# Setup-phase semaphores split by purpose, with two layout constants tidied

A Trainium2 kernel in raw Bass, reviewed for correctness before it was run.

## The reference

~~~python
import numpy as np
import jax
import jax.numpy as jnp
def _softmax(x, axis=-1):
    return jax.nn.softmax(x, axis=axis)
def _gelu(x):
    return jax.nn.gelu(x, approximate=True)
def _silu(x):
    return jax.nn.silu(x)
def _sigmoid(x):
    return jax.nn.sigmoid(x)
def _layernorm(x, axis=-1, eps=1e-5):
    m = jnp.mean(x, axis=axis, keepdims=True)
    v = jnp.var(x, axis=axis, keepdims=True)
    return (x - m) / jnp.sqrt(v + eps)
def _scatter_add(tgt, idx, src, axis=0):
    return tgt.at[idx].add(src)
def _segment_sum(src, seg, n):
    return jax.ops.segment_sum(src, seg, n)
kernel_name = 'mk_conv_seq_d1_conv_nchw32_0fd8ea'
def setup_inputs(seed: int = 0):
    np.random.seed(seed)
    _w = jnp.asarray
    def _rec_inputs():
        import jax
        import jax.numpy as jnp
        _gk = jax.random.key(seed)
        x = -7.109e-05 + 0.9999 * jax.random.normal(jax.random.fold_in(_gk, 1), (8, 32, 512, 512), jnp.float32)
        return x
    x = _rec_inputs()
    def _L0_conv_setup():
        import jax, jax.numpy as jnp
        import numpy as np
        from jax import lax
        B, CIN, COUT, H, W, K, KS = (8, 32, 32, 512, 512, 4, 3)
        EPS = 1e-05
        key = jax.random.key(seed)
        ks = jax.random.split(key, 4)
        x = jax.random.normal(ks[0], (B, CIN, H, W), jnp.float32)
        kernels = jax.random.normal(ks[1], (K, COUT, CIN, KS, KS), jnp.float32) * 0.05
        w_att = jax.random.normal(ks[2], (K, CIN), jnp.float32) * 0.1
        b_att = jax.random.normal(ks[3], (K,), jnp.float32) * 0.01
        gamma = jnp.ones((COUT,), jnp.float32)
        beta = jnp.zeros((COUT,), jnp.float32)
        return {'x': x, 'kernels': kernels, 'w_att': w_att, 'b_att': b_att, 'gamma': gamma, 'beta': beta}
    _L0_conv_all = _L0_conv_setup()
    _L0_conv_in = {k: v for k, v in _L0_conv_all.items() if k in ('kernels', 'w_att', 'b_att', 'gamma', 'beta', )}
    del _L0_conv_all
    return {
        "x": x,
        "L0_conv_kernels": _L0_conv_in["kernels"],
        "L0_conv_w_att": _L0_conv_in["w_att"],
        "L0_conv_b_att": _L0_conv_in["b_att"],
        "L0_conv_gamma": _L0_conv_in["gamma"],
        "L0_conv_beta": _L0_conv_in["beta"],
    }
def reference(x, L0_conv_kernels, L0_conv_w_att, L0_conv_b_att, L0_conv_gamma, L0_conv_beta):
    import jax
    import jax.numpy as jnp
    def _L0_conv_ref(x, kernels, w_att, b_att, gamma, beta):
        import jax, jax.numpy as jnp
        import numpy as np
        from jax import lax
        B, CIN, COUT, H, W, K, KS = (8, 32, 32, 512, 512, 4, 3)
        EPS = 1e-05
        pooled = x.mean(axis=(2, 3))
        att = jax.nn.softmax(pooled @ w_att.T + b_att, axis=1)
        k_comb = jnp.einsum('bk,koiuv->boiuv', att, kernels)
        def conv_one(xi, wi):
            return lax.conv_general_dilated(xi[None], wi, window_strides=(1, 1), padding='SAME', dimension_numbers=('NCHW', 'OIHW', 'NCHW'))[0]
        out = jax.vmap(conv_one)(x, k_comb)
        mean = out.mean(axis=(0, 2, 3))
        var = out.var(axis=(0, 2, 3))
        scale = (gamma * lax.rsqrt(var + EPS))[None, :, None, None]
        out = (out - mean[None, :, None, None]) * scale + beta[None, :, None, None]
        return jnp.maximum(out, 0.0)
    def _gn(v, G=16, eps=1e-5):
        B_, C_, H_, W_ = v.shape
        g = v.reshape(B_, G, C_ // G, H_, W_)
        m = jnp.mean(g, axis=(2, 3, 4), keepdims=True)
        s = jnp.var(g, axis=(2, 3, 4), keepdims=True)
        return ((g - m) / jnp.sqrt(s + eps)).reshape(v.shape)
    def _ln_c(v, eps=1e-6):
        m = jnp.mean(v, axis=1, keepdims=True)
        s = jnp.var(v, axis=1, keepdims=True)
        return (v - m) / jnp.sqrt(s + eps)
    def _ln_t(v, eps=1e-5):
        m = jnp.mean(v, axis=-1, keepdims=True)
        s = jnp.var(v, axis=-1, keepdims=True)
        return (v - m) / jnp.sqrt(s + eps)
    def _to_tokens(v):
        B_, C_, H_, W_ = v.shape
        return v.reshape(B_, C_, H_ * W_).transpose(0, 2, 1)
    def _from_tokens(t, like):
        B_, C_, H_, W_ = like.shape
        return t.transpose(0, 2, 1).reshape(B_, C_, H_, W_)
    x = _L0_conv_ref(x, L0_conv_kernels, L0_conv_w_att, L0_conv_b_att, L0_conv_gamma, L0_conv_beta)
    return x
_drawn_inputs = setup_inputs
def setup_inputs(seed=0):
    import zlib
    import numpy as np
    out = dict(_drawn_inputs(seed))
    spreads = {'L0_conv_gamma': (1.0, 0.2), 'L0_conv_beta': (0.0, 0.1)}
    factors = {'L0_conv_w_att': 56.985, 'L0_conv_b_att': 4.224}
    for name, (base, spread) in spreads.items():
        noise = np.random.default_rng([zlib.crc32(name.encode()), seed]).standard_normal(out[name].shape)
        drawn = base * np.exp(spread * noise) if base else spread * noise
        out[name] = jnp.asarray(drawn.astype(out[name].dtype))
    for name, factor in factors.items():
        out[name] = (out[name] * factor).astype(out[name].dtype)
    return out
~~~

## The kernel before

This version passed the check below.

~~~python
from contextlib import ExitStack
import concourse.bass as bass
from concourse import mybir
ALU = mybir.AluOpType
ACT = mybir.ActivationFunctionType
AX_X = mybir.AxisListType.X
F32 = mybir.dt.float32
F32R = mybir.dt.float32r
P = 128
EPS = 1e-5
def dynamic_conv_batchnorm_relu(
    nc: bass.Bass,
    x: bass.AP,
    kernels: bass.AP,
    w_att: bass.AP,
    b_att: bass.AP,
    gamma: bass.AP,
    beta: bass.AP,
    out: bass.AP,
):
    B, CI, H, W = x.shape
    K, CO, _, KS, _ = kernels.shape
    assert (CI, CO, KS) == (32, 32, 3) and K * CO == P
    TAPS = KS + 1
    X = W // 2
    WIN = 8
    TILES = H // (2 * WIN)
    LOADED = WIN // 2 + 1
    PAIRS = 2
    G = P // CI
    ROW = 2 * (X + 3)
    ODD = X + 3
    FLAT = H * W // P
    BANK = 512
    CHUNKS = TILES * 4
    PIXELS = B * H * W
    RING_OUT = 4
    RING_IN = 8
    assert TILES % 2 == 0 and CI == TILES
    with ExitStack() as ctx:
        def sb(name, shape, dt=F32):
            return ctx.enter_context(nc.sbuf_tensor(name, shape, dt))
        def sem(name):
            return ctx.enter_context(nc.semaphore(name))
        PITCH = CO * 2 * WIN * W + 1024
        raws = [nc.dram_tensor(f"raw_conv{i}", [B // 2 * TILES, PITCH], F32, kind="Internal").ap() for i in range(2)]
        arena = sb("arena", [P, 4, FLAT])
        raw_tile = arena[:, 0:2, :].rearrange("p s (w c) -> p s w c", w=WIN)
        norm_tile = arena[:, :, :].rearrange("p s (j r c f) -> p s f r j c", j=2, r=2, f=2)
        x_tile = sb("x_tile", [P, 2, LOADED, W])
        ahead = sb("ahead", [P, RING_IN - 1, FLAT])
        read_tile = [ahead[:, i, :] for i in range(RING_IN - 1)]
        read_tile += [x_tile[:, 0, :, :].rearrange("p v x -> p (v x)")[:, 0:FLAT]]
        head = sb("head", [P, 2, WIN + 1, ROW], F32R)
        rest = sb("rest", [P, 2, WIN + 1, ROW], F32R)
        w_head = sb("w_head", [P, TAPS, P], F32R)
        w_rest = sb("w_rest", [P, TAPS, P], F32R)
        w_sum = sb("w_sum", [P, TAPS * P])
        w_each = sb("w_each", [P, K, TAPS, CO, 2, 2])
        k_raw = ahead[:, 0, 0:CI * KS * KS].rearrange("p (i u v) -> p i u v", i=CI, u=KS)
        k_rows = ahead[:, 1, 0:2 * KS * P].rearrange("p (r v g i) -> p r v g i", r=2, v=KS, g=G)
        ident = ahead[:, 2, 0:P]
        ones = sb("ones", [P, P])
        same_channel = sb("same_channel", [P, CO, G])
        zeros = sb("zeros", [CI, W])
        sums = sb("sums", [P, CI])
        pooled = sb("pooled", [P, CI])
        watt = sb("watt", [P, K, CI])
        batt = sb("batt", [P, K])
        prod = sb("prod", [P, K, CI])
        logit = sb("logit", [P, K])
        small = sb("small", [P, 4])
        expo = sb("expo", [P, K])
        att = sb("att", [P, K])
        stats = sb("stats", [P, CHUNKS, 6])
        triples = sb("triples", [P, B, 3])
        count = sb("count", [P, 1])
        sample_mv = sb("sample_mv", [P, 2])
        total = sb("total", [P, 2])
        own = sb("own", [P, 4])
        by_channel = sb("by_channel", [P, 8, CO])
        gam = sb("gam", [P, CO])
        bet = sb("bet", [P, CO])
        scale = sb("scale", [P, CO])
        shift = sb("shift", [P, CO])
        ps = ctx.enter_context(nc.psum_tensor("ps", [P, 8, BANK], F32))
        params_loaded = sem("params_loaded")
        kernels_loaded = sem("kernels_loaded")
        first_loaded = [sem(f"first_loaded{i}") for i in range(4)]
        x_loaded = [sem(f"x_loaded{i}") for i in range(2)]
        pool_loaded = [sem(f"pool_loaded{i}") for i in range(2)]
        raw_written = [sem(f"raw_written{i}") for i in range(2)]
        read_loaded = [sem(f"read_loaded{i}") for i in range(RING_IN)]
        out_written = [sem(f"out_written{i}") for i in range(RING_OUT)]
        pool_summed = sem("pool_summed")
        zeros_set = sem("zeros_set")
        consts_set = sem("consts_set")
        sel_cleared = sem("sel_cleared")
        k_rows_set = sem("k_rows_set")
        taps_turned = sem("taps_turned")
        w_each_done = sem("w_each_done")
        pool_total = sem("pool_total")
        pool_total_read = sem("pool_total_read")
        logits_ready = sem("logits_ready")
        exp_ready = sem("exp_ready")
        w_sum_chain = sem("w_sum_chain")
        w_head_ready = sem("w_head_ready")
        w_rest_ready = sem("w_rest_ready")
        att_chain = sem("att_chain")
        head_ready = sem("head_ready")
        rest_ready = sem("rest_ready")
        odd_head_low_ready = sem("odd_head_low_ready")
        odd_head_up_ready = sem("odd_head_up_ready")
        odd_rest_ready = sem("odd_rest_ready")
        pair_done = sem("pair_done")
        raw_copied = sem("raw_copied")
        stats_done = sem("stats_done")
        aggr_done = sem("aggr_done")
        fin_chain = sem("fin_chain")
        mean_ready = sem("mean_ready")
        var_ready = sem("var_ready")
        dev_ready = sem("dev_ready")
        meansum_ready = sem("meansum_ready")
        varsum_ready = sem("varsum_ready")
        sqrt_ready = sem("sqrt_ready")
        scale_ready = sem("scale_ready")
        normalised = sem("normalised")
        ATT_STEPS = 4
        W_SUM_STEPS = 2 + K
        def tiles_of_sample(eng, b, step):
            step(b, 0, 0)
            step(b, 1, 1)
            with eng.Fori(1, TILES // 2 - 1) as j:
                step(b, 2 * j, 0)
                step(b, 2 * j + 1, 1)
            step(b, TILES - 2, 0)
            step(b, TILES - 1, 1)
        def all_samples(eng, sample):
            sample(0, 0)
            with eng.Fori(1, B // 2) as b:
                sample(b, 0)
            with eng.Fori(B // 2, B - 1) as b:
                sample(b, 1)
            sample(B - 1, 1)
        def fixed(v):
            return isinstance(v, int)
        def pooled_beside(t, slot):
            if fixed(t) and t < 2:
                return [(2 * t, 0), (2 * t + 1, 1)]
            if fixed(t) and t >= TILES - 2:
                return []
            return [(t + 2, slot)]
        block = ctx.enter_context(nc.Block())
        @block.sync
        def _(sp):
            sp.dma_start(k_raw[:, :, :, :], kernels.rearrange("k o i u v -> (k o) i u v")).then_inc(kernels_loaded, 16)
            def load_channel(b, c, slot, signal):
                src = x[bass.ds(b, 1), bass.ds(c, 1), :, :].rearrange("b c (p h) w -> (b c p) (h w)", p=P)
                sp.dma_start(arena[:, slot, :], src).then_inc(signal, 16)
            for c in range(4):
                load_channel(0, c, c, first_loaded[c])
            sp.dma_start(watt[:, :, :], w_att.partition_broadcast(P)).then_inc(params_loaded, 16)
            sp.dma_start(batt[:, :], b_att.partition_broadcast(P)).then_inc(params_loaded, 16)
            sp.dma_start(gam[:, :], gamma.partition_broadcast(P)).then_inc(params_loaded, 16)
            sp.dma_start(bet[:, :], beta.partition_broadcast(P)).then_inc(params_loaded, 16)
            def load_x(b, t, slot):
                top, bottom = fixed(t) and t == 0, fixed(t) and t == TILES - 1
                for g in range(G):
                    cuts = [(0, LOADED if g < 2 else LOADED - 1)]
                    if bottom and g == 1:
                        cuts = [(0, LOADED - 1), (LOADED - 1, LOADED)]
                    if not bottom and g == 0:
                        cuts = [(0, 1), (1, LOADED)]
                    for v0, v1 in cuts:
                        dst = x_tile[g * CI:(g + 1) * CI, slot, v0:v1, :]
                        if (top and g == 0 and v0 == 0) or (bottom and g == 1 and v0 == LOADED - 1):
                            src = zeros[:, :].unsqueeze(1)
                        else:
                            at = 2 * WIN * t + 4 * v0 - (4 if g == 0 else 0)
                            src = x[bass.ds(b, 1), :, bass.ds(at, 4 * (v1 - v0)), :]
                            src = src.rearrange("b c (v o) x -> (b c) v o x", o=4)[:, :, (g - 1) % 4, :]
                        sp.dma_start(dst, src).then_inc(x_loaded[slot], 16)
            with sp.Fori(1, CI // 4) as u:
                for s in range(4):
                    sp.wait_ge(pool_summed, 4 * u + s - 3)
                    load_channel(0, 4 * u + s, s, first_loaded[s])
            def tile(b, t, slot, channels):
                n = TILES * b + t
                if fixed(n) and n == 0:
                    sp.wait_ge(zeros_set, 2)
                if not fixed(n) or n >= 2:
                    sp.wait_ge(rest_ready, n - 1)
                load_x(b, t, slot)
                if fixed(b) and b == B - 1:
                    return
                for c, s in channels:
                    sp.wait_ge(pool_summed, CI * (b + 1) + c - 1)
                    load_channel(b + 1, c, 2 + s, pool_loaded[s])
            def sample(b, i):
                tile(b, 0, 0, [])
                tile(b, 1, 1, [(0, 0), (1, 1)])
                tile(b, 2, 0, [(2, 0), (3, 1)])
                with sp.Fori(1, TILES // 2 - 2) as j:
                    tile(b, 2 * j + 1, 1, [(2 * j + 2, 0)])
                    tile(b, 2 * j + 2, 0, [(2 * j + 3, 1)])
                tile(b, TILES - 3, 1, [(CI - 2, 0)])
                tile(b, TILES - 2, 0, [(CI - 1, 1)])
                tile(b, TILES - 1, 1, [])
            all_samples(sp, sample)
            def read(b, c, slot, i):
                tiles = raws[i][bass.ds(TILES * (b - i * B // 2), TILES), 0:PITCH - 1024]
                tiles = tiles.rearrange("t (o q w x) -> t o q w x", o=CO, q=G, w=WIN)
                for jb in range(G):
                    src = tiles[:, bass.ds(c, 1), :, 2 * jb:2 * jb + 2, :].rearrange("t o q j x -> (t o) q (j x)")
                    dst = read_tile[slot][jb:P:G, :].rearrange("p (q x) -> p q x", q=G)
                    sp.dma_start(dst, src).then_inc(read_loaded[slot], 16)
            def write(b, c, slot):
                dst = out[bass.ds(b, 1), bass.ds(c, 1), :, :].rearrange("b c (p r) x -> (b c p) (r x)", p=P)
                slot = slot % RING_OUT
                sp.dma_start(dst, arena[:, slot, :]).then_inc(out_written[slot], 16)
            for s in range(2):
                sp.wait_ge(raw_written[s], 16 * TILES // 2)
            for s in range(RING_IN):
                if s == RING_IN - 1:
                    sp.wait_ge(rest_ready, B * TILES)
                read(0, s, s, 0)
            for s in range(2):
                sp.wait_ge(raw_written[s], 16 * B * TILES // 2)
            def ring(b, u, next_b, next_u, i):
                for s in range(RING_IN):
                    sp.wait_ge(normalised, 2 * (CO * b + RING_IN * u + s) + 2)
                    if next_b is not None:
                        read(next_b, RING_IN * next_u + s, s, i)
                    write(b, RING_IN * u + s, s)
            def channels(b, i):
                with sp.Fori(0, CO // RING_IN - 1) as u:
                    ring(b, u, b, u + 1, i)
            LAST_U = CO // RING_IN - 1
            for i in range(2):
                with sp.Fori(i * B // 2, (i + 1) * B // 2 - 1) as b:
                    channels(b, i)
                    ring(b, LAST_U, b + 1, 0, i)
                b = (i + 1) * B // 2 - 1
                channels(b, i)
                if i == 0:
                    ring(b, LAST_U, b + 1, 0, 1)
                else:
                    ring(b, LAST_U, None, None, 1)
            for s in range(RING_OUT):
                sp.wait_ge(out_written[s], 16 * B * CO // RING_OUT)
        @block.gpsimd
        def _(pool):
            nc.gpsimd.memset(zeros[:, :], 0.0).then_inc(zeros_set, 1)
            nc.gpsimd.memset(x_tile[2 * CI:P, :, LOADED - 1, :], 0.0).then_inc(zeros_set, 1)
            pool.wait_ge(zeros_set, 2)
            nc.gpsimd.memset(ident[:, :], 0.0).then_inc(sel_cleared, 1)
            nc.gpsimd.memset(same_channel[:, :, :], 0.0).then_inc(sel_cleared, 1)
            nc.gpsimd.memset(ones[:, :], 1.0).then_inc(consts_set, 1)
            pool.wait_ge(sel_cleared, 2)
            nc.gpsimd.affine_select(out=ident[:, :], in_=ident[:, :], compare_op=ALU.not_equal, fill=1.0,
                                    base=0, pattern=[[-1, P]], channel_multiplier=1).then_inc(consts_set, 1)
            for off in range(G):
                pool.wait_ge(sel_cleared, 2 + off)
                nc.gpsimd.affine_select(out=same_channel[:, :, :], in_=same_channel[:, :, :],
                                        compare_op=ALU.not_equal, fill=1.0 / G, base=-off,
                                        pattern=[[-G, CO], [0, G]],
                                        channel_multiplier=1).then_inc(sel_cleared, 1)
        def split_view(t, slot):
            return t[:, slot, 0:WIN + 1:2, :].rearrange("p w (f c) -> p w f c", f=2)[:, :, :, 0:X]
        def x_view(slot):
            return x_tile[:, slot, :, :].rearrange("p w (c f) -> p w f c", f=2)
        def upper_of_odd(t, slot):
            return t[2 * CI:P, slot, 1:WIN:2, :], t[0:2 * CI, slot, 2:WIN + 1:2, :].bitcast(F32)
        def lower_of_odd(t, slot):
            return t[0:2 * CI, slot, 1:WIN:2, :], t[2 * CI:P, slot, 0:WIN:2, :].bitcast(F32)
        @block.scalar
        def _(act):
            def sum_channel(c, slot):
                nc.scalar.activation(arena[:, slot, :], arena[:, slot, :], ACT.Copy,
                                     accum_out=sums[:, bass.ds(c, 1)]).then_inc(pool_summed, 1)
            def sum_next(b, c, s):
                act.wait_ge(pool_loaded[s], 8 * (CI * (b - 1) + c - s) + 16)
                sum_channel(c, 2 + s)
            def exponentials(b):
                act.wait_ge(logits_ready, b + 1)
                nc.scalar.activation(expo[:, :], logit[:, :], ACT.Exp, bias=small[:, 0:1],
                                     accum_out=small[:, 1:2]).then_inc(exp_ready, 1)
            def split_head(b, t, slot):
                act.wait_ge(x_loaded[slot], 40 * (TILES * b + t - slot) + 80)
                nc.scalar.activation(split_view(head, slot), x_view(slot), ACT.Copy).then_inc(head_ready, 1)
            def split_w_head(b):
                act.wait_ge(w_sum_chain, W_SUM_STEPS * (b + 1))
                if not fixed(b) or b > 0:
                    act.wait_ge(pair_done, PAIRS * TILES * b)
                nc.scalar.activation(w_head[:, :, :].rearrange("p s m -> p (s m)"), w_sum[:, :],
                                     ACT.Copy).then_inc(w_head_ready, 1)
            def copy_head(n, slot):
                act.wait_ge(head_ready, n + 1)
                to, of = lower_of_odd(head, slot)
                nc.scalar.activation(to, of, ACT.Copy).then_inc(odd_head_low_ready, 1)
            def copy_pair(n, half, slot):
                act.wait_ge(pair_done, PAIRS * n + half + 1)
                bank = 4 * slot + 2 * half
                nc.scalar.activation(raw_tile[:, slot, 4 * half:4 * half + 4, :].rearrange("p w c -> p (w c)"),
                                     ps[:, bank:bank + 2, :].rearrange("p a n -> p (a n)"),
                                     ACT.Copy).then_inc(raw_copied, 1)
            def write_raw(n, slot, i):
                act.wait_ge(raw_copied, PAIRS * n + PAIRS)
                dst = raws[i][bass.ds(n - i * B // 2 * TILES, 1), 0:PITCH - 1024].rearrange("n (p x) -> (n p) x", p=P)
                act.dma_start(dst, raw_tile[:, slot, :, :].rearrange("p w x -> p (w x)")).then_inc(raw_written[slot], 16)
            with act.Fori(0, CI // 4) as u:
                for s in range(4):
                    act.wait_ge(first_loaded[s], 16 * u + 16)
                    sum_channel(4 * u + s, s)
            exponentials(0)
            act.wait_ge(zeros_set, 2)
            split_head(0, 0, 0)
            split_w_head(0)
            copy_head(0, 0)
            def step(b, t, slot, i):
                n = TILES * b + t
                other = 1 - slot
                if not (fixed(t) and t == 0):
                    copy_pair(n - 1, 1, other)
                    write_raw(n - 1, other, i)
                last = fixed(n) and n == B * TILES - 1
                if not last:
                    if fixed(t) and t == TILES - 1:
                        split_head(b + 1, 0, other)
                    else:
                        split_head(b, t + 1, other)
                    copy_head(n + 1, other)
                pool_next(b, t, slot)
                if not fixed(n) or n >= 2:
                    act.wait_ge(raw_written[slot], 8 * (n - slot))
                    act.wait_ge(stats_done, PAIRS * n - 2)
                copy_pair(n, 0, slot)
                if fixed(t) and t == TILES - 1:
                    if not (fixed(b) and b == B - 1):
                        split_w_head(b + 1)
                    copy_pair(n, 1, slot)
                    write_raw(n, slot, i)
            def pool_next(b, t, slot):
                if fixed(b) and b == B - 1:
                    return
                if fixed(t) and t == 0:
                    act.wait_ge(pool_total, b + 1)
                for c, s in pooled_beside(t, slot):
                    sum_next(b + 1, c, s)
                if fixed(t) and t == TILES - 2:
                    exponentials(b + 1)
            all_samples(act, lambda b, i: tiles_of_sample(act, b, lambda b, t, slot: step(b, t, slot, i)))
            act.wait_ge(varsum_ready, 1)
            nc.scalar.activation(by_channel[:, 2, :], by_channel[:, 1, :], ACT.Sqrt).then_inc(sqrt_ready, 1)
            act.wait_ge(scale_ready, 1)
            def normalise(b, u, first=False):
                for s in range(RING_IN):
                    act.wait_ge(read_loaded[s], 64 * (CO // RING_IN * b + u) + 64)
                    so = s % RING_OUT
                    if not first or s >= RING_OUT:
                        act.wait_ge(out_written[so], 16 * (CO // RING_OUT * b + RING_IN // RING_OUT * u + s // RING_OUT))
                    elif s < 2:
                        act.wait_ge(raw_written[s], 16 * B * TILES // 2)
                    c = bass.ds(RING_IN * u + s, 1)
                    source = read_tile[s].rearrange("p (r f j x) -> p f r j x", r=2, f=2, j=2)
                    for f in range(2):
                        nc.scalar.activation(norm_tile[:, so, f, :, :, :], source[:, f, :, :, :], ACT.Relu,
                                             bias=shift[:, c], scale=scale[:, c]).then_inc(normalised, 1)
            normalise(0, 0, first=True)
            with act.Fori(1, CO // RING_IN) as u:
                normalise(0, u)
            with act.Fori(1, B) as b:
                with act.Fori(0, CO // RING_IN) as u:
                    normalise(b, u)
        @block.vector
        def _(dve):
            for t in (head, rest):
                pads = t[:, :, :, :].rearrange("p s w (f c) -> p (s w) f c", f=2)[:, :, :, X:]
                nc.vector.memset(pads.bitcast(F32), 0.0).then_inc(k_rows_set, 1)
            nc.vector.memset(w_each[:, :, :, :, :, :], 0.0).then_inc(k_rows_set, 1)
            nc.vector.memset(k_rows[:, :, :, :, :], 0.0).then_inc(k_rows_set, 1)
            nc.vector.memset(triples[:, :, :], float(H * W // G)).then_inc(k_rows_set, 1)
            dve.wait_ge(kernels_loaded, 16)
            dve.wait_ge(k_rows_set, 4)
            for ro in range(2):
                nc.vector.tensor_copy(k_rows[:, ro, :, ro:ro + KS, :],
                                      k_raw[:, :, :, :].rearrange("p i u v -> p v u i")).then_inc(k_rows_set, 1)
            dve.wait_ge(taps_turned, 1)
            for ro in range(2):
                for dx in range(KS):
                    i = ro * KS + dx
                    turned = ps[:, i // 4, (i % 4) * P:(i % 4 + 1) * P].rearrange("p (k o) -> p k o", k=K)
                    for f in range(2):
                        last = nc.vector.tensor_copy(w_each[:, :, dx + f, :, ro, f], turned)
            last.then_inc(w_each_done, 1)
            def attention(b):
                k0 = ATT_STEPS * b
                dve.wait_ge(pool_total, b + 1)
                nc.vector.tensor_scalar(pooled[:, :], ps[:, 3, 0:CI], 1.0 / (H * W), None,
                                        ALU.mult).then_inc(pool_total_read, 1)
                dve.wait_ge(pool_total_read, b + 1)
                nc.vector.tensor_tensor(prod[:, :, :], watt[:, :, :],
                                        pooled[:, :].unsqueeze(1).to_broadcast([P, K, CI]),
                                        ALU.mult).then_inc(att_chain, 1)
                dve.wait_ge(att_chain, k0 + 1)
                nc.vector.tensor_reduce(logit[:, :], prod[:, :, :], AX_X, ALU.add).then_inc(att_chain, 1)
                dve.wait_ge(att_chain, k0 + 2)
                nc.vector.tensor_tensor(logit[:, :], logit[:, :], batt[:, :], ALU.add).then_inc(att_chain, 1)
                dve.wait_ge(att_chain, k0 + 3)
                nc.vector.tensor_reduce(small[:, 2:3], logit[:, :], AX_X, ALU.max).then_inc(att_chain, 1)
                dve.wait_ge(att_chain, k0 + 4)
                nc.vector.tensor_scalar(small[:, 0:1], small[:, 2:3], -1.0, None, ALU.mult).then_inc(logits_ready, 1)
            def combine(b):
                k0 = W_SUM_STEPS * b
                dve.wait_ge(exp_ready, b + 1)
                nc.vector.reciprocal(small[:, 3:4], small[:, 1:2]).then_inc(w_sum_chain, 1)
                dve.wait_ge(w_sum_chain, k0 + 1)
                nc.vector.tensor_scalar(att[:, :], expo[:, :], small[:, 3:4], None, ALU.mult).then_inc(w_sum_chain, 1)
                for k in range(K):
                    one = w_each[:, k, :, :, :, :].rearrange("p s o r f -> p (s o r f)")
                    dve.wait_ge(w_sum_chain, k0 + 2 + k)
                    if k == 0:
                        last = nc.vector.tensor_scalar(w_sum[:, :], one, att[:, 0:1], None, ALU.mult)
                    else:
                        last = nc.vector.scalar_tensor_tensor(out=w_sum[:, :], in0=one, scalar=att[:, k:k + 1],
                                                              in1=w_sum[:, :], op0=ALU.mult, op1=ALU.add)
                    last.then_inc(w_sum_chain, 1)
            def split_w_rest(b):
                dve.wait_ge(w_head_ready, b + 1)
                nc.vector.tensor_tensor(w_rest[:, :, :].rearrange("p s m -> p (s m)"), w_sum[:, :],
                                        w_head[:, :, :].rearrange("p s m -> p (s m)").bitcast(F32),
                                        ALU.subtract).then_inc(w_rest_ready, 1)
            def split_rest(n, slot):
                dve.wait_ge(head_ready, n + 1)
                nc.vector.tensor_tensor(split_view(rest, slot), x_view(slot), split_view(head, slot).bitcast(F32),
                                        ALU.subtract).then_inc(rest_ready, 1)
            def copy_odd(n, slot):
                to, of = upper_of_odd(head, slot)
                nc.vector.tensor_copy(to, of).then_inc(odd_head_up_ready, 1)
                dve.wait_ge(rest_ready, n + 1)
                for half in (lower_of_odd, upper_of_odd):
                    to, of = half(rest, slot)
                    nc.vector.tensor_copy(to, of).then_inc(odd_rest_ready, 1)
            def pair_stats(n, t, half, slot):
                dve.wait_ge(raw_copied, PAIRS * n + half + 1)
                for a in range(2):
                    last = nc.vector.bn_stats(stats[:, bass.ds(4 * t + 2 * half + a, 1), :].rearrange("p o s -> p (o s)"),
                                              raw_tile[:, slot, 4 * half + 2 * a:4 * half + 2 * a + 2, :]
                                              .rearrange("p w c -> p (w c)"))
                last.then_inc(stats_done, 1)
            def tile_stats(n, t, slot):
                for half in range(PAIRS):
                    pair_stats(n, t, half, slot)
            def aggregate(b):
                dve.wait_ge(stats_done, PAIRS * TILES * (b + 1))
                nc.vector.memset(count[:, :], float(H * W // G))
                nc.vector.bn_aggr(sample_mv[:, :], stats[:, :, :].rearrange("p c s -> p (c s)")).then_inc(aggr_done, 1)
                dve.wait_ge(aggr_done, 3 * b + 1)
                one = triples[:, bass.ds(b, 1), :].rearrange("p o s -> p (o s)")
                nc.vector.tensor_copy(one[:, 1:2], sample_mv[:, 0:1]).then_inc(aggr_done, 1)
                nc.vector.tensor_scalar(one[:, 2:3], sample_mv[:, 1:2], float(H * W // G), None,
                                        ALU.mult).then_inc(aggr_done, 1)
                dve.wait_ge(aggr_done, 3 * b + 3)
            dve.wait_ge(params_loaded, 16 * 4)
            attention(0)
            combine(0)
            split_rest(0, 0)
            split_w_rest(0)
            copy_odd(0, 0)
            def step(b, t, slot):
                n = TILES * b + t
                other = 1 - slot
                last_sample = fixed(b) and b == B - 1
                final = fixed(t) and t == TILES - 1
                makes_kernel = fixed(t) and t == TILES - 2 and not last_sample
                if makes_kernel:
                    attention(b + 1)
                if not (final and last_sample):
                    split_rest(n + 1, other)
                    copy_odd(n + 1, other)
                if makes_kernel:
                    combine(b + 1)
                if final and not last_sample:
                    split_w_rest(b + 1)
                if not (fixed(t) and t == 0):
                    tile_stats(n - 1, t - 1, other)
                elif not (fixed(b) and b == 0):
                    tile_stats(n - 1, TILES - 1, other)
                    aggregate(b - 1)
            all_samples(dve, lambda b, i: tiles_of_sample(dve, b, step))
            tile_stats(B * TILES - 1, TILES - 1, 1)
            aggregate(B - 1)
            chain = [0]
            def link(ins):
                chain[0] += 1
                ins.then_inc(fin_chain, 1)
                dve.wait_ge(fin_chain, chain[0])
            nc.vector.bn_aggr(total[:, :], triples[:, :, :].rearrange("p b s -> p (b s)")).then_inc(mean_ready, 1)
            dve.wait_ge(meansum_ready, 1)
            link(nc.vector.tensor_copy(own[:, 0:1], ps[:, 0, 0:1]))
            link(nc.vector.tensor_tensor(own[:, 1:2], total[:, 0:1], own[:, 0:1], ALU.subtract))
            link(nc.vector.tensor_tensor(own[:, 2:3], own[:, 1:2], own[:, 1:2], ALU.mult))
            link(nc.vector.tensor_tensor(own[:, 3:4], own[:, 2:3], total[:, 1:2], ALU.add))
            quarter = same_channel[:, :, 0]
            link(nc.vector.tensor_scalar(by_channel[:, 3, :], quarter, own[:, 3:4], None, ALU.mult))
            nc.vector.tensor_scalar(by_channel[:, 4, :], quarter, total[:, 0:1], None, ALU.mult).then_inc(dev_ready, 1)
            dve.wait_ge(var_ready, 1)
            nc.vector.tensor_scalar(by_channel[:, 1, :], ps[:, 1, 0:CO], EPS, None, ALU.add).then_inc(varsum_ready, 1)
            link(nc.vector.tensor_copy(by_channel[:, 0, :], ps[:, 1, CO:2 * CO]))
            dve.wait_ge(sqrt_ready, 1)
            mean, var, root, rstd, square, product, factor, sharp = (by_channel[:, i, :] for i in range(8))
            link(nc.vector.reciprocal(rstd, root))
            link(nc.vector.tensor_tensor(square, rstd, rstd, ALU.mult))
            link(nc.vector.tensor_tensor(product, square, var, ALU.mult))
            link(nc.vector.tensor_scalar(factor, product, -0.5, 1.5, ALU.mult, ALU.add))
            link(nc.vector.tensor_tensor(sharp, factor, rstd, ALU.mult))
            link(nc.vector.tensor_tensor(scale[:, :], sharp, gam[:, :], ALU.mult))
            link(nc.vector.tensor_tensor(square, scale[:, :], mean, ALU.mult))
            nc.vector.tensor_tensor(shift[:, :], bet[:, :], square, ALU.subtract).then_inc(scale_ready, 1)
        @block.tensor
        def _(pe):
            pe.wait_ge(k_rows_set, 7)
            pe.wait_ge(consts_set, 2)
            for ro in range(2):
                for dx in range(KS):
                    i = ro * KS + dx
                    rows = k_rows[:, ro, dx, :, :].rearrange("p g i -> p (g i)")
                    last = nc.tensor.matmul(ps[:, i // 4, (i % 4) * P:(i % 4 + 1) * P], rows, ident[:, :],
                                            start=True, stop=True)
            last.then_inc(taps_turned, 1)
            def total_pool(b):
                pe.wait_ge(pool_summed, CI * (b + 1))
                nc.tensor.matmul(ps[:, 3, 0:CI], ones[:, :], sums[:, :], start=True, stop=True).then_inc(pool_total, 1)
            total_pool(0)
            def step(b, t, slot):
                n = TILES * b + t
                if not fixed(n) or n >= 2:
                    pe.wait_ge(raw_copied, PAIRS * n - 2)
                if fixed(t) and t == 0:
                    pe.wait_ge(w_head_ready, b + 1)
                pools = fixed(t) and t == TILES - 2 and not (fixed(b) and b == B - 1)
                pe.wait_ge(odd_head_low_ready, n + 1)
                pe.wait_ge(odd_head_up_ready, n + 1)
                for bank in range(4):
                    if bank == 1 and pools:
                        total_pool(b + 1)
                    if bank == 3 and pools:
                        pe.wait_ge(pool_total_read, b + 2)
                    for i, (w, part) in enumerate(((w_head, head), (w_rest, head), (w_head, rest))):
                        if i == 1 and bank == 0 and fixed(t) and t == 0:
                            pe.wait_ge(w_rest_ready, b + 1)
                        if i == 2 and bank == 0:
                            pe.wait_ge(odd_rest_ready, 2 * n + 2)
                        for s in range(TAPS):
                            at = (ODD - 1, 0, ODD, 1)[s]
                            last = nc.tensor.matmul(ps[:, 4 * slot + bank, :], w[:, s, :],
                                                    part[:, slot, 2 * bank:2 * bank + 2, at:at + X],
                                                    start=(i == 0 and s == 0), stop=(i == 2 and s == TAPS - 1))
                    if bank % 2:
                        last.then_inc(pair_done, 1)
            all_samples(pe, lambda b, i: tiles_of_sample(pe, b, step))
            pe.wait_ge(sel_cleared, 6)
            pe.wait_ge(mean_ready, 1)
            pe.wait_ge(raw_copied, PAIRS * B * TILES)
            sel = same_channel[:, :, :].rearrange("p c g -> p (c g)")
            nc.tensor.matmul(ps[:, 0, 0:1], sel, total[:, 0:1], start=True, stop=True).then_inc(meansum_ready, 1)
            pe.wait_ge(dev_ready, 1)
            nc.tensor.matmul(ps[:, 1, 0:2 * CO], ones[:, :], by_channel[:, 3:5, :], start=True,
                             stop=True).then_inc(var_ready, 1)
_INS = ['x', 'L0_conv_kernels', 'L0_conv_w_att', 'L0_conv_b_att', 'L0_conv_gamma', 'L0_conv_beta']
def kernel(**inputs):
    import numpy as _np
    import concourse.bacc as _bacc
    from concourse import mybir as _mybir
    from concourse.bass_utils import run_bass_kernel_spmd as _run
    nc = _bacc.Bacc("TRN2", target_bir_lowering=False, num_devices=1)
    arrays, args = {}, []
    for name in _INS:
        a = _np.ascontiguousarray(inputs[name])
        arrays[f"in_{name}_dram"] = a
        args.append(nc.dram_tensor(f"in_{name}_dram", a.shape, _mybir.dt.from_np(a.dtype), kind="ExternalInput").ap())
    shape = inputs['x'].shape[:1] + (inputs['L0_conv_kernels'].shape[1],) + inputs['x'].shape[2:]
    args.append(nc.dram_tensor("out_dram", shape, _mybir.dt.float32, kind="ExternalOutput").ap())
    dynamic_conv_batchnorm_relu(nc, *args)
    r = _run(nc, [arrays], core_ids=[0])
    return r.results[0]["out_dram"]
~~~

## The change

The change gives each group of setup writes its own semaphore. `same_channel_set` covers the channel selector, `consts_set` covers `ones` and `ident`, `k_rows_set` covers only the kernel rows, and `buffers_set` covers the pads, `w_each` and `triples`. Waits move to the points where each buffer is first needed, and `combine(0)` now waits explicitly for the `w_each` copies. An unneeded GpSimd wait on `zeros_set` is dropped, `PIXELS` is removed, and `PITCH - 1024` becomes the named `TILE_ELEMENTS`. The arithmetic is meant to stay the same.

~~~diff
--- before.py
+++ after.py
@@ -32,18 +32,18 @@
     ODD = X + 3
     FLAT = H * W // P
     BANK = 512
     CHUNKS = TILES * 4
-    PIXELS = B * H * W
     RING_OUT = 4
     RING_IN = 8
     assert TILES % 2 == 0 and CI == TILES
     with ExitStack() as ctx:
         def sb(name, shape, dt=F32):
             return ctx.enter_context(nc.sbuf_tensor(name, shape, dt))
         def sem(name):
             return ctx.enter_context(nc.semaphore(name))
-        PITCH = CO * 2 * WIN * W + 1024
+        TILE_ELEMENTS = CO * 2 * WIN * W
+        PITCH = TILE_ELEMENTS + 1024
         raws = [nc.dram_tensor(f"raw_conv{i}", [B // 2 * TILES, PITCH], F32, kind="Internal").ap() for i in range(2)]
         arena = sb("arena", [P, 4, FLAT])
         raw_tile = arena[:, 0:2, :].rearrange("p s (w c) -> p s w c", w=WIN)
         norm_tile = arena[:, :, :].rearrange("p s (j r c f) -> p s f r j c", j=2, r=2, f=2)
@@ -94,9 +94,10 @@
         out_written = [sem(f"out_written{i}") for i in range(RING_OUT)]
         pool_summed = sem("pool_summed")
         zeros_set = sem("zeros_set")
         consts_set = sem("consts_set")
-        sel_cleared = sem("sel_cleared")
+        same_channel_set = sem("same_channel_set")
+        buffers_set = sem("buffers_set")
         k_rows_set = sem("k_rows_set")
         taps_turned = sem("taps_turned")
         w_each_done = sem("w_each_done")
         pool_total = sem("pool_total")
@@ -207,9 +208,9 @@
                 tile(b, TILES - 2, 0, [(CI - 1, 1)])
                 tile(b, TILES - 1, 1, [])
             all_samples(sp, sample)
             def read(b, c, slot, i):
-                tiles = raws[i][bass.ds(TILES * (b - i * B // 2), TILES), 0:PITCH - 1024]
+                tiles = raws[i][bass.ds(TILES * (b - i * B // 2), TILES), 0:TILE_ELEMENTS]
                 tiles = tiles.rearrange("t (o q w x) -> t o q w x", o=CO, q=G, w=WIN)
                 for jb in range(G):
                     src = tiles[:, bass.ds(c, 1), :, 2 * jb:2 * jb + 2, :].rearrange("t o q j x -> (t o) q (j x)")
                     dst = read_tile[slot][jb:P:G, :].rearrange("p (q x) -> p q x", q=G)
@@ -251,21 +252,20 @@
         @block.gpsimd
         def _(pool):
             nc.gpsimd.memset(zeros[:, :], 0.0).then_inc(zeros_set, 1)
             nc.gpsimd.memset(x_tile[2 * CI:P, :, LOADED - 1, :], 0.0).then_inc(zeros_set, 1)
-            pool.wait_ge(zeros_set, 2)
-            nc.gpsimd.memset(ident[:, :], 0.0).then_inc(sel_cleared, 1)
-            nc.gpsimd.memset(same_channel[:, :, :], 0.0).then_inc(sel_cleared, 1)
             nc.gpsimd.memset(ones[:, :], 1.0).then_inc(consts_set, 1)
-            pool.wait_ge(sel_cleared, 2)
+            nc.gpsimd.memset(ident[:, :], 0.0).then_inc(consts_set, 1)
+            nc.gpsimd.memset(same_channel[:, :, :], 0.0).then_inc(same_channel_set, 1)
+            pool.wait_ge(consts_set, 2)
             nc.gpsimd.affine_select(out=ident[:, :], in_=ident[:, :], compare_op=ALU.not_equal, fill=1.0,
                                     base=0, pattern=[[-1, P]], channel_multiplier=1).then_inc(consts_set, 1)
             for off in range(G):
-                pool.wait_ge(sel_cleared, 2 + off)
+                pool.wait_ge(same_channel_set, 1 + off)
                 nc.gpsimd.affine_select(out=same_channel[:, :, :], in_=same_channel[:, :, :],
                                         compare_op=ALU.not_equal, fill=1.0 / G, base=-off,
                                         pattern=[[-G, CO], [0, G]],
-                                        channel_multiplier=1).then_inc(sel_cleared, 1)
+                                        channel_multiplier=1).then_inc(same_channel_set, 1)
         def split_view(t, slot):
             return t[:, slot, 0:WIN + 1:2, :].rearrange("p w (f c) -> p w f c", f=2)[:, :, :, 0:X]
         def x_view(slot):
             return x_tile[:, slot, :, :].rearrange("p w (c f) -> p w f c", f=2)
@@ -305,9 +305,9 @@
                                      ps[:, bank:bank + 2, :].rearrange("p a n -> p (a n)"),
                                      ACT.Copy).then_inc(raw_copied, 1)
             def write_raw(n, slot, i):
                 act.wait_ge(raw_copied, PAIRS * n + PAIRS)
-                dst = raws[i][bass.ds(n - i * B // 2 * TILES, 1), 0:PITCH - 1024].rearrange("n (p x) -> (n p) x", p=P)
+                dst = raws[i][bass.ds(n - i * B // 2 * TILES, 1), 0:TILE_ELEMENTS].rearrange("n (p x) -> (n p) x", p=P)
                 act.dma_start(dst, raw_tile[:, slot, :, :].rearrange("p w x -> p (w x)")).then_inc(raw_written[slot], 16)
             with act.Fori(0, CI // 4) as u:
                 for s in range(4):
                     act.wait_ge(first_loaded[s], 16 * u + 16)
@@ -375,18 +375,19 @@
         @block.vector
         def _(dve):
             for t in (head, rest):
                 pads = t[:, :, :, :].rearrange("p s w (f c) -> p (s w) f c", f=2)[:, :, :, X:]
-                nc.vector.memset(pads.bitcast(F32), 0.0).then_inc(k_rows_set, 1)
-            nc.vector.memset(w_each[:, :, :, :, :, :], 0.0).then_inc(k_rows_set, 1)
+                nc.vector.memset(pads.bitcast(F32), 0.0).then_inc(buffers_set, 1)
+            nc.vector.memset(w_each[:, :, :, :, :, :], 0.0).then_inc(buffers_set, 1)
             nc.vector.memset(k_rows[:, :, :, :, :], 0.0).then_inc(k_rows_set, 1)
-            nc.vector.memset(triples[:, :, :], float(H * W // G)).then_inc(k_rows_set, 1)
+            nc.vector.memset(triples[:, :, :], float(H * W // G)).then_inc(buffers_set, 1)
             dve.wait_ge(kernels_loaded, 16)
-            dve.wait_ge(k_rows_set, 4)
+            dve.wait_ge(k_rows_set, 1)
             for ro in range(2):
                 nc.vector.tensor_copy(k_rows[:, ro, :, ro:ro + KS, :],
                                       k_raw[:, :, :, :].rearrange("p i u v -> p v u i")).then_inc(k_rows_set, 1)
             dve.wait_ge(taps_turned, 1)
+            dve.wait_ge(buffers_set, 4)
             for ro in range(2):
                 for dx in range(KS):
                     i = ro * KS + dx
                     turned = ps[:, i // 4, (i % 4) * P:(i % 4 + 1) * P].rearrange("p (k o) -> p k o", k=K)
@@ -415,8 +416,10 @@
                 dve.wait_ge(exp_ready, b + 1)
                 nc.vector.reciprocal(small[:, 3:4], small[:, 1:2]).then_inc(w_sum_chain, 1)
                 dve.wait_ge(w_sum_chain, k0 + 1)
                 nc.vector.tensor_scalar(att[:, :], expo[:, :], small[:, 3:4], None, ALU.mult).then_inc(w_sum_chain, 1)
+                if fixed(b) and b == 0:
+                    dve.wait_ge(w_each_done, 1)
                 for k in range(K):
                     one = w_each[:, k, :, :, :, :].rearrange("p s o r f -> p (s o r f)")
                     dve.wait_ge(w_sum_chain, k0 + 2 + k)
                     if k == 0:
@@ -518,10 +521,10 @@
             link(nc.vector.tensor_tensor(square, scale[:, :], mean, ALU.mult))
             nc.vector.tensor_tensor(shift[:, :], bet[:, :], square, ALU.subtract).then_inc(scale_ready, 1)
         @block.tensor
         def _(pe):
-            pe.wait_ge(k_rows_set, 7)
-            pe.wait_ge(consts_set, 2)
+            pe.wait_ge(k_rows_set, 3)
+            pe.wait_ge(consts_set, 3)
             for ro in range(2):
                 for dx in range(KS):
                     i = ro * KS + dx
                     rows = k_rows[:, ro, dx, :, :].rearrange("p g i -> p (g i)")
@@ -558,9 +561,9 @@
                                                     start=(i == 0 and s == 0), stop=(i == 2 and s == TAPS - 1))
                     if bank % 2:
                         last.then_inc(pair_done, 1)
             all_samples(pe, lambda b, i: tiles_of_sample(pe, b, step))
-            pe.wait_ge(sel_cleared, 6)
+            pe.wait_ge(same_channel_set, 1 + G)
             pe.wait_ge(mean_ready, 1)
             pe.wait_ge(raw_copied, PAIRS * B * TILES)
             sel = same_channel[:, :, :].rearrange("p c g -> p (c g)")
             nc.tensor.matmul(ps[:, 0, 0:1], sel, total[:, 0:1], start=True, stop=True).then_inc(meansum_ready, 1)
~~~

## The check

The check is the build for the chip, then a run in the instruction-level simulator with its race detector on. The run must end, and the outputs must be finite and agree with the reference within bounds. The ways it can end:

A. it passes
B. a data race: two accesses to the same memory (SBUF, PSUM or DRAM) that nothing orders, a PSUM bank conflict among them
C. a semaphore race: a wait that different increments can meet, or an increment or clear that is not ordered with a wait and can change what the wait sees
D. deadlock or hang: instructions wait on each other for ever, whether the build finds the cycle, the simulator stops, or the run times out
E. NaN or inf turns up in an output or on the way
F. wrong values: finite, but they differ from the reference by more than the check allows
G. a read of memory that was never written or still holds another tile's data, or an access out of bounds
H. the build refuses the kernel: no space, an operand or instruction that the hardware rules do not allow, or a check of the builder such as low-precision accumulation
I. the chip stops the program with an error

## The review, before the run

The compute and the DMA loops are untouched. The risk lies in orderings that the old shared counters supplied by accident, and in the new thresholds.

**Pads of `head` and `rest` (least trusted place).**
- PE used to wait `k_rows_set` at 7, which included both pad memsets. It now waits for 3, which counts none of them.
- DVE runs `dve.wait_ge(buffers_set, 4)` before the `w_each` copies, so every later DVE increment follows the memsets.
- PE reads `head` only after `pe.wait_ge(odd_head_up_ready, n + 1)`, which DVE's `copy_odd` signals. It reads `rest` only after `odd_rest_ready` at `2 * n + 2`, also from DVE. Both come after the wait on 4.
- ACT's `copy_head` copies whole rows of `head`, pads included. Before the first one, ACT runs `exponentials(0)`, which waits `logits_ready` at 1. DVE signals that in `attention(0)`, after the `buffers_set` wait. This is closed.

**`buffers_set`.** Increments are `head`, `rest`, `w_each` and `triples`, which makes 4. The single wait is for 4, so no subset can meet it. The `triples` writes in `aggregate` come later on DVE.

**`k_rows_set`.**
- The memset gives 1. DVE waits for 1 before the two copies that overwrite `k_rows`.
- The copies bring it to 3, and PE waits for exactly 3.
- `k_raw` is still guarded by `kernels_loaded` at 16.

**`w_each`.**
- The memset is ordered before the twelve copies by `buffers_set`.
- The copies write distinct `(dx + f, ro, f)` places. The last one raises `w_each_done` to 1.
- `combine(0)` waits for 1 before reading. The test `fixed(b) and b == 0` holds only for that call, since later calls pass `b + 1`. Nothing clears the semaphore, and its increment is earlier in DVE's own stream, so it cannot hang.

**`consts_set`.**
- The `ones` and `ident` memsets make 2. GpSimd waits for 2 before the `affine_select` on `ident`, and no third increment exists before that wait.
- The select makes 3. PE's wait of 3 covers `ones` and the finished `ident`. Keeping the old threshold of 2 would have let PE read a zero `ident`; it was raised.

**`same_channel_set`.**
- The memset gives 1. Rounds `off` = 0..3 wait for 1, 2, 3, 4 and each adds 1, so the final value is 5.
- PE waits `1 + G` = 5. DVE's read of `quarter` follows `meansum_ready`, which PE raises after that wait.

**Dropped `pool.wait_ge(zeros_set, 2)`.**
- The GpSimd instructions after it touch `ident`, `same_channel` and `ones`, never `zeros` or `x_tile`.
- SP waits `zeros_set` at 2 before the first `load_x`. ACT waits for 2 before `split_head(0, 0, 0)`.
- DVE reads the zeroed rows of `x_tile` only after `head_ready`, which ACT raises after its own wait.
- The late reload through `read_tile[7]` covers 2048 of 2560 elements, rows 0 to 3. The memset is on row 4, so they do not overlap.

**Reuse of `ahead`.** `k_raw`, `k_rows` and `ident` are overwritten by `read` only after SP waits on `raw_written`. That chain runs through ACT, `pair_done` and PE, after the tap matmuls. It is unchanged.

**PSUM.** The tap matmuls, pooling total and convolution keep their banks and flags, and the last two keep their waits, so there is no new collision or accumulation order.

**Names and shapes.** All uses of `sel_cleared` are replaced, and `PIXELS` had no use. `TILE_ELEMENTS` is 32·2·8·512 = 262144, equal to the old `PITCH - 1024`, so both DRAM slices are unchanged. One extra semaphore fits within the 256 that the Trainium skill's overview gives per core, of which some are reserved.

**Numerics.** No operand, constant or order of arithmetic changes.

Chances: A 95%, B 2%, C 1%, D 0.5%, E 0.3%, F 0.4%, G 0.4%, H 0.3%, I 0.1%.

Forecast: A.

## The result

The version failed with a data race.

~~~text
RaceCondition: Serialization hazard (Pool instruction with Q7 core 0 writing SBUF partitions 64-79 then Pool instruction with Q7 core 4 writing SBUF partitions 64-79): the earlier instruction is Pool instruction #6 and engine Pool is only synchronized with Pool instructions through #4 when the current instruction issues; two Q7 cores both reading, or both writing, the same 16 SBUF partitions at the same time can corrupt data and hang the Pool engine (seen on trn2 hardware). Make the Pool engine wait for the earlier instruction's completion before it issues the current one.
Earlier instruction:
I-3027 :  PL Memset out=[dt.float32@x_tile_set+329728:[[5120, 64], [2560, 2], [1, 512]]] mode=Const constant=0  update:S[zeros_set]++1
Current instruction:
I-3028 :  PL Memset out=[dt.float32@ones_set:[[128, 128], [1, 128]]] mode=Const constant=1065353216  update:S[consts_set]++1
~~~

## The repair

A later version passed the same check. Against the failing version:

~~~diff
--- before.py
+++ after.py
@@ -253,6 +253,7 @@
         def _(pool):
             nc.gpsimd.memset(zeros[:, :], 0.0).then_inc(zeros_set, 1)
             nc.gpsimd.memset(x_tile[2 * CI:P, :, LOADED - 1, :], 0.0).then_inc(zeros_set, 1)
+            pool.wait_ge(zeros_set, 2)
             nc.gpsimd.memset(ones[:, :], 1.0).then_inc(consts_set, 1)
             nc.gpsimd.memset(ident[:, :], 0.0).then_inc(consts_set, 1)
             nc.gpsimd.memset(same_channel[:, :, :], 0.0).then_inc(same_channel_set, 1)
~~~

## Why

**The fault.** The change deleted `pool.wait_ge(zeros_set, 2)`, which stood between the memset of `x_tile[2 * CI:P, :, LOADED - 1, :]` and the full-width GpSimd setup writes. Nothing then made GpSimd wait for that memset before issuing the memset of `ones`.

The two writes touch different bytes. What they share is partitions 64 to 127, and in the group of 16 that the message names they are served by different Q7 cores:

- `2 * CI` is 64, so the first memset covers partitions 64 to 127. The tool prints its start as element 329728 with 5120 elements per partition. That is 64 · 5120 + 2048, and 2048 is 4 · 512, so it is partition 64, slot 0, row 4 of `x_tile`.
- The second memset is printed as `[[128, 128], [1, 128]]`, which is 128 partitions from partition 0.
- For the 128-partition write, partitions 64-79 fall to core 4, since 4 · 16 = 64. For the write that starts at partition 64, the message gives the same partitions to core 0. The message therefore counts cores from the instruction's first partition.

The order of events follows. Core 0 writes `x_tile` in partitions 64-79. Core 4 has no need to wait for core 0 and can write `ones` in the same partitions at the same time. The Trainium skill's GPSIMD page says that consecutive Pool instructions are not a barrier between cores, and that a core starts its next share as soon as it has finished its own. The checker finds Pool synchronised with its own instructions only through #4, while the memset of `x_tile` is #6, and it reports the hazard.

**The repair.** It adds one line, `pool.wait_ge(zeros_set, 2)`, directly after the `x_tile` memset. `zeros_set` has exactly two increments, one from each earlier memset, so reaching 2 means both have completed. This is a cure: it supplies the wait that the message asks for and hides nothing from the checker.

**What has nothing to do with it.** The repair leaves every other edit of the failing version in place, and that version passed. The split into `same_channel_set`, `buffers_set` and `consts_set`, the new thresholds, the wait on `w_each_done` and `TILE_ELEMENTS` are therefore not at fault. Writing `ones` before `ident` is not at fault either, since the passing version keeps that order.

The remaining neighbours fit the same account. The memsets of `ones`, `ident` and `same_channel` all start at partition 0 and span 128 partitions, so each core meets its own partitions again. They run without waits between them in the version that passed. The memset of `zeros` lies on partitions 0 to 31 and shares no partition with the `x_tile` memset that follows it.

**What stays open.** The runs do not show whether the two writes would have left wrong bytes. The message also names only partitions 64-79. By the same count, cores 1 to 3 would meet cores 5 to 7 on partitions 80 to 127, but the message reports one pair alone. Keeping the old order, with the memset of `ident` first and no wait, should raise the same hazard, because `ident` is also full width (not run).

## On a chip

By the tool message, two Q7 cores writing the same 16 partitions at once can corrupt data and hang the Pool engine, and it says this was seen on trn2 hardware. The GPSIMD page supports the missing order between cores, but its measured case is a stale read rather than two writes. No chip run of this kernel is shown.

## The review in hindsight

The review did look at the deleted line and closed it too soon: "The GpSimd instructions after it touch `ident`, `same_channel` and `ones`, never `zeros` or `x_tile`." Its argument treated two GpSimd writes as needing order only when they share bytes or feed each other, and it then checked the users on SP, ACT and DVE and the late reload, not the cores that do the writing.

Two things in the code called for another look. The slice `x_tile[2 * CI:P, ...]` starts at partition 64 with 64 partitions, while `ones` is `[P, P]` from partition 0, so, by the message's count, the memsets divide the partitions among the eight cores differently. The deleted wait also guarded no data that the following GpSimd instructions use, yet it sat exactly where the partition range changed. The GPSIMD page's warning about consecutive Pool instructions pointed the same way. The exact rule, that cores count from the first partition (inferred from the core numbers printed) and that writes to different bytes still collide, comes from the tool message.

The counts for `buffers_set`, `k_rows_set`, `consts_set` and `same_channel_set` were right, and the repaired run agrees with them.

## What to carry to other kernels

Before removing a wait between two GpSimd instructions, compare their start partitions and partition counts as well as their bytes. If they start at different partitions and their ranges overlap, different Q7 cores can write the same 16 partitions, and the later instruction then needs a wait on the earlier one's completion. In the runs above, full-width writes from partition 0 followed one another without waits and passed, while a full-width write issued after a write starting at partition 64, with no wait between them, did not.
